# A change to a kernel

A Trainium2 kernel in raw Bass. Each change is traced through the code before it is run; then its result is given, and at the end why.

## The inputs

From the reference program:

~~~python
kernel_name = 'mk_conv_attn_hybrid_d4_conv_nchw96_3a7fa9'
~~~

The reference program's inputs, by name, type and shape:

~~~text
x: float32 [64, 96, 28, 28]
L0_conv_r_w1: float32 [24, 96]
L0_conv_r_b1: float32 [24]
L0_conv_r_w2: float32 [4, 24]
L0_conv_r_b2: float32 [4]
L0_conv_exp_w: float32 [576, 96]
L0_conv_bn1_g: float32 [576]
L0_conv_bn1_b: float32 [576]
L0_conv_bn1_m: float32 [576]
L0_conv_bn1_v: float32 [576]
L0_conv_dw_w: float32 [4, 576, 5, 5]
L0_conv_bn2_g: float32 [576]
L0_conv_bn2_b: float32 [576]
L0_conv_bn2_m: float32 [576]
L0_conv_bn2_v: float32 [576]
L0_conv_se_w1: float32 [24, 576]
L0_conv_se_b1: float32 [24]
L0_conv_se_w2: float32 [576, 24]
L0_conv_se_b2: float32 [576]
L0_conv_pw_w: float32 [4, 96, 576]
L0_conv_bn3_g: float32 [96]
L0_conv_bn3_b: float32 [96]
L0_conv_bn3_m: float32 [96]
L0_conv_bn3_v: float32 [96]
L1_conv_W_in: float32 [96, 384]
L1_conv_b_in: float32 [384]
L1_conv_w_dw: float32 [192, 1, 3, 3]
L1_conv_b_dw: float32 [192]
L1_conv_A_log: float32 [768, 16]
L1_conv_Dp: float32 [768]
L1_conv_W_x: float32 [768, 38]
L1_conv_W_delta: float32 [6, 768]
L1_conv_b_delta: float32 [768]
L1_conv_ln_g: float32 [192]
L1_conv_ln_b: float32 [192]
L1_conv_W_out: float32 [192, 96]
L2_attn_w1: float32 [192, 96]
L2_attn_bn1_gamma: float32 [192]
L2_attn_bn1_beta: float32 [192]
L2_attn_bn1_mean: float32 [192]
L2_attn_bn1_var: float32 [192]
L2_attn_r: float32 [192, 192]
L2_attn_i: float32 [192, 192]
L2_attn_rb: float32 [192]
L2_attn_ib: float32 [192]
L2_attn_w2: float32 [96, 192]
L2_attn_bn2_gamma: float32 [96]
L2_attn_bn2_beta: float32 [96]
L2_attn_bn2_mean: float32 [96]
L2_attn_bn2_var: float32 [96]
L2_ffn_W1: float32 [384, 96]
L2_ffn_b1: float32 [384]
L2_ffn_W2: float32 [96, 384]
L2_ffn_b2: float32 [96]
L3_attn_Wqkv: float32 [96, 288]
L3_attn_bqkv: float32 [288]
L3_attn_Wff: float32 [96, 96]
L3_attn_bff: float32 [96]
L3_ffn_W1: float32 [384, 96]
L3_ffn_b1: float32 [384]
L3_ffn_W2: float32 [96, 384]
L3_ffn_b2: float32 [96]
~~~

## The kernel

This version passes the check below. Parts that the changes do not touch are left out, as marked.

~~~python
import concourse.bass as bass
from concourse import mybir
from contextlib import ExitStack
F32 = mybir.dt.float32
F16 = mybir.dt.float16
F8 = mybir.dt.float8e5
ALU = mybir.AluOpType
ACT = mybir.ActivationFunctionType
C = 96
HW = 28
L = HW * HW
HALF = L // 2
E = 4
HID = 6 * C
T0 = 6
G = 4
GC = C // G
KT = 5
KP = KT * GC
TAPS = T0 * KT * G
M0 = HID // 64
RHID = 24
D2 = 192
NS = 16
S3 = D2 // 64
IMAGES = M0 + S3
DR = 6
NK = 6
DECAYS = 2
PRODS = 2
STATES = 4
BSLOTS = 4
SLOTS = 2
PAIRS = [(s, m, r) for s in range(S3) for m in range(NS // 2) for r in range(2)]
NP = len(PAIRS)
NU = 2 * NP
TURNS = NP // 2
GROUP = NP // S3
HH = 192
FT = 99
FQ = 4
FN = FQ * FT
HFF = 384
PW = 32
PIX = PW * PW
HROWS = 14 * PW
SETUP_LINKS = 51
LEAD_LINKS = 4
TAIL_LINKS = 2
DVE_LINKS = LEAD_LINKS + TAIL_LINKS
TK = 112
NT = L // TK
class Signal:
    def __init__(self, sem, per, first=0):
        self.sem, self.per, self.first = sem, per, first
    def at(self, i, count=None):
        return i * self.per + self.first + (self.per if count is None else count)
def later(i):
    return not (isinstance(i, int) and i == 0)
END = 1000
LOG_EXP = "natural_log_exp_and_others"
MIXER_AT, FFN_AT, ATTN_AT = 12, (58, 84), 70
def slot(k):
    return 2 * k - 0.9
NEAR = 2
SECOND = 1.2
CONVS = (("expand", 0), ("expand", 1), ("expand", 2), ("expand", 3), ("conv", 0, 0), ("conv", 0, 1), ("conv", 1, 0), ("expand", 4), ("conv", 1, 1),
         ("conv", 2, 0), ("expand", 5), ("conv", 2, 1), ("expand", 6), ("conv", 3, 0), ("expand", 7), ("conv", 3, 1), ("expand", 8),
         ("conv", 4, 0), ("conv", 4, 1), ("conv", 5, 0), ("conv", 5, 1))
CONV_SLOTS = (1, 2, 3, 4, 6, 7, 9, 10, 11, 13, 14, 15, 16, 17, 18, 19, 20, 21, 23, 24, 26)
HEAD = {name: slot(k) for name, k in zip(CONVS, CONV_SLOTS)}
HEAD.update({("hidden",): 53.1, ("gate",): 55.1, ("point", 0): 58.1, ("point", 1): 60.3, ("group",): 63.1,
             ("proj", 0): 67.1, ("proj", 1): 69.1, ("proj", 2): 71.1, ("conv3", 0): 73.1, ("conv3", 1): 75.1, ("conv3", 2): 77.1,
             ("dbl",): 81.1, ("delta", 0, 0): 84.3, ("delta", 0, 1): 85.1, ("delta", 1, 0): 87.1, ("delta", 1, 1): 89.1,
             ("mix", 0): 91.1, ("mix", 1): 93.1})
FAR = {("delta", m, h): slot(k) + SECOND * h for m, k in ((2, 8), (3, 12), (4, 22), (5, 25)) for h in range(2)}
AT = {**HEAD, **FAR}
READ_AT = {name: at + (2.4 if name[0] in ("conv", "conv3", "mix") else 1.8) for name, at in HEAD.items()}
READ_AT.update({("hidden",): 54.5, ("gate",): 56.5, ("dbl",): 83.9, ("delta", 0, 0): 86.0, ("delta", 0, 1): 87.0, ("delta", 1, 0): 89.0, ("delta", 1, 1): 91.0})
READ_AT.update({("delta", m, h): AT["delta", m, 0] + (1.4, 1.8)[h] for m in range(NEAR, NK) for h in range(2)})
LOG_AT = {0: (87.6, 88.6, 91.0), 1: (91.6, 92.6, 94.0)}
LOG_AT.update({m: (AT["delta", m, 0] + 3.4, AT["delta", m, 0] + 5.4, AT["delta", m, 0] + 6.9) for m in range(NEAR, NK)})
KERNEL_AT = ((3, 5), (7, 9), (17, 19), (25, 27), (33, 35), (41, 43))
def in_order(places):
    return {name: n for n, name in enumerate(sorted(places, key=places.get))}
FIRST, LOOP, LAST = 0, 1, 2
ORDER = [in_order({("first mix", 0): -2.0, ("first mix", 1): -1.0, **HEAD}), in_order(AT), in_order(FAR)]
def rounds_before(span):
    stage, p = span
    return 0 if stage == FIRST else len(ORDER[FIRST]) + p * len(ORDER[LOOP])
def bank(span, *name):
    return rounds_before(span) + ORDER[span[0]][name] + 1
def go_on(steps, at):
    while steps and min(s.at for s in steps) <= at:
        min(steps, key=lambda s: s.at).next()
class Beside:
    def __init__(self, steps):
        self.steps, self.at = steps, -END
        self.next()
    def next(self):
        self.at = next(self.steps, END + 1)
class Chain:
    def __init__(self, eng, sem, per):
        self.eng, self.sem, self.per, self.at, self.base = eng, sem, per, 0, 0
    def link(self, ins, alone=None):
        self.at += 1
        ins.then_inc(self.sem, 1)
        value = self.base + self.at
        self.eng.wait_ge(self.sem, value)
        if alone is not None:
            alone()
def build(nc, NB, A):
    ctx = ExitStack()
    with ctx:
        def sb(name, shape, dt=F32):
            return ctx.enter_context(nc.sbuf_tensor(name, shape, dt))
        def ps(name, cols):
            return ctx.enter_context(nc.psum_tensor(name, [128, cols], F32))
        def sig(name, per=1, first=0):
            return Signal(ctx.enter_context(nc.semaphore(name)), per, first)
        Y = ps("scan_sum", 512)
        S = ps("state_sum", 1024)
        DP = ps("decay_even", 1024)
        TT = ps("pair", 1024)
        P = ps("bank", 512)
        T = [TT[:, 0:512], TT[:, 512:1024]]
# ... lines 127 to 232 left out
        bc_dram = nc.dram_tensor("bc_rows", [NB, 1 + 2 * NS, L], F32).ap()
        x1_dram = nc.dram_tensor("x1_kept", [NB, C, L], F32).ap()
        hid_dram = nc.dram_tensor("expanded_images", [HID, PIX], F32).ap()
        xx_dram = nc.dram_tensor("conv_in_images", [D2, PIX], F32).ap()
# ... lines 237 to 253 left out
        even_r, odd_r = sig("even_decay", NP), sig("odd_decay", NP)
        drive_r, state_r, folded, prod_r, summed = (sig("drive_ready", NU), sig("state_ready", NU), sig("states_folded", NP),
                                                    sig("prod_ready", NP), sig("summed", NP))
        y_r, xs_r = sig("y_ready", S3), sig("xn_again")
# ... lines 258 to 276 left out
        def param(dst, src):
            loads.append((dst, src))
        def bc(ap, p):
            return ap.partition_broadcast(p)
# ... lines 281 to 305 left out
        PARAMS = 16 * len(loads)
        xg = A["x"].rearrange("b c l -> c b l")
        PG = min(4, NB)
# ... lines 309 to 314 left out
        def decay_of(j):
            return decay[:, j // 2 % DECAYS, :] if j % 2 else DP[:, 0:L]
        def u_of(m):
            return xc[m // 2][:, :] if m % 2 == 0 else xc[m // 2][:, ::-1]
        def rows_in(t, h):
            return rep_in[t % 2][h], 16 * KT * (t // 2 + 1)
        def rows3_in(s):
            return rep3_in[s % 2], 96 * (s // 2 + 1)
        def image_out(c):
            return image_st[c % 2], 32 * (c // 2 + 1)
        def sample_of(t, i):
            return t[i, :, :] if isinstance(i, int) else t[bass.ds(i, 1), :, :].rearrange("b c l -> (b c) l")
        @block.sync
        def _(sp):
            def alone():
                sp.sem_inc(sp_go.sem, 1)
# ... lines 331 to 344 left out
            def load_x(i):
                src = sample_of(A["x"], i)
                if later(i):
                    sp.wait_ge(x1_st.sem, x1_st.at(i, 0))
                sp.dma_start(xin[:, :], src).then_inc(x_in.sem, 16)
            def load_x1(i):
                src = sample_of(x1_dram, i)
                if later(i):
                    sp.wait_ge(x2_r.sem, x2_r.at(i, 0))
                else:
                    sp.wait_ge(x1_st.sem, x1_st.at(0))
                sp.dma_start(x1[:, :], src).then_inc(x1_in.sem, 16)
            def row(i, n, p):
                t = bc_dram[i, 1 + n, :] if isinstance(i, int) else bc_dram[bass.ds(i, 1), 1 + n, :].rearrange("b l -> (b l)")
                return t.partition_broadcast(p)
            def load_b(b, src):
                sp.dma_start(Bb[:, b % BSLOTS, :], src).then_inc(b_ld[b % BSLOTS].sem, 16)
            def pair_rows(i, q):
                return [row(i, NS + 2 * (q % (NS // 2)) + e, 64) for e in range(2)]
            def load_c(q, pair):
                for e, src in enumerate(pair):
                    sp.dma_start(Cb[64 * e:64 * e + 64, q % SLOTS, :], src).then_inc(c_ld[q % SLOTS].sem, 16)
            def inputs(i, ahead):
                yield 0.0
                if ahead:
                    load_x(i + 1)
                yield 20.0
                load_x1(i)
            def b_rows(i, ahead):
                for b in range(BSLOTS, 2 * TURNS + (BSLOTS if ahead else 0)):
                    q, e = divmod(b - BSLOTS, 2)
                    yield 4 * q + 1.9 + 0.8 * e
                    src = row(i if b < 2 * TURNS else i + 1, b % NS, 128)
                    if b == 2 * TURNS:
                        sp.wait_ge(bc_st.sem, bc_st.at(i + 1))
                        alone()
                    sp.wait_ge(drive_r.sem, drive_r.at(i, 4 * q + 2 + e + 1))
                    load_b(b, src)
            def c_rows(i, ahead):
                for q in range(1, TURNS + (1 if ahead else 0)):
                    yield 4 * q - 2.4 if q > 1 else 2.0
                    pair = pair_rows(i if q < TURNS else i + 1, q)
                    if q > 1:
                        sp.wait_ge(prod_r.sem, prod_r.at(i, 2 * q - 2))
                    elif later(i):
                        sp.wait_ge(prod_r.sem, prod_r.at(i, 0))
                    load_c(q, pair)
            def images(i, span):
                for c in range(IMAGES):
                    name = ("expand", c) if c < M0 else ("proj", c - M0)
                    t, row0 = (hid_dram, 64 * c) if c < M0 else (xx_dram, 64 * (c - M0))
                    yield READ_AT[name] + 0.5
                    sp.wait_ge(bank_read.sem, bank(span, *name))
                    for h in range(2):
                        sp.dma_start(t[row0:row0 + 64, 2 * PW + HROWS * h:2 * PW + HROWS * h + HROWS],
                                     image[64 * h:64 * h + 64, c % 2, :]).then_inc(image_st[c % 2].sem, 16)
            def shifted(i, span, h):
                for t in range(T0):
# ... lines 403 to 407 left out
                    for c in range(first, last + 1):
                        stored, count = image_out(c)
                        sp.wait_ge(stored.sem, stored.at(i, count))
                        alone()
                    if t == 0 and not later(i):
                        sp.wait_ge(s_border.sem, 16 * 2 * IMAGES)
                    loaded, _ = rows_in(t, h)
# ... lines 415 to 417 left out
            def shifted3(i, span):
                for s in range(S3):
                    yield max(READ_AT["proj", s] + 2.0, AT["conv3", s - 2] + 1.6 if s >= 2 else 0.0)
                    sp.wait_ge(bank_filled.sem, bank(span, "conv", T0 - 1, s) if s < 2 else bank(span, "conv3", s - 2))
                    alone()
                    stored, count = image_out(M0 + s)
                    sp.wait_ge(stored.sem, stored.at(i, count))
                    loaded, _ = rows3_in(s)
                    for h in range(2):
                        for dy in range(3):
                            src = xx_dram[64 * s:64 * s + 64, PW * (14 * h + 1 + dy):PW * (14 * h + 1 + dy) + HROWS].rearrange("(g c) l -> c g l", g=2)
                            sp.dma_start(rep[32 * dy:32 * dy + 32, s % 2, 2 * h:2 * h + 2, :], src).then_inc(loaded.sem, 16)
            def experts(span):
                yield AT["point", 1] + 3.0
                sp.wait_ge(bank_filled.sem, bank(span, "point", 1))
                sp.dma_start(pww, A["pww"]).then_inc(stack_in.sem, 16)
                yield AT["proj", 2] + 2.0
                sp.wait_ge(bank_filled.sem, bank(span, "proj", 2))
                sp.dma_start(dww, A["dww"]).then_inc(stack_in.sem, 16)
            def lead(i, span):
                return [Beside(images(i, span)), Beside(shifted(i, span, 0)), Beside(shifted(i, span, 1)), Beside(shifted3(i, span)),
                        Beside(experts(span))]
            def period(i, ahead):
                loaders = [Beside(inputs(i, ahead)), Beside(b_rows(i, ahead)), Beside(c_rows(i, ahead))]
                go_on(loaders + (lead(i + 1, (LOOP, i)) if ahead else []), END)
            def store(i):
                sp.wait_ge(o_r.sem, o_r.at(i))
                sp.dma_start(sample_of(A["out"], i), t2[:, :]).then_inc(out_st.sem, 16)
            sp.wait_ge(s_prep.sem, 2)
            load_x(0)
            go_on(lead(0, (FIRST, 0)), END)
            sp.wait_ge(bc_st.sem, bc_st.at(0))
            for b in range(BSLOTS):
# ... lines 451 to 461 left out
        def _(pe):
            def alone():
                pe.sem_inc(pe_go.sem, 1)
            def mm(out, lhsT, rhs, start=True, stop=True):
                return pe.matmul(out, lhsT, rhs, start=start, stop=stop)
# ... lines 467 to 473 left out
            def half(t, h):
                return t[:, h * HALF:(h + 1) * HALF]
            def expand(i, span, c):
                yield AT["expand", c]
                pe.wait_ge(bank_read.sem, bank(span, "expand", c) - 1)
                if c == 0:
                    pe.wait_ge(x_in.sem, x_in.at(i))
                for h in range(2):
                    last = mm(P[64 * h:64 * h + 64, 0:HALF], expT[:, 64 * c:64 * c + 64], half(xin, h))
                last.then_inc(bank_filled.sem, 1)
            def conv(i, span, t, h):
                for dx, wait in enumerate((0.0, 0.3, 0.6, 1.2, 1.5)):
                    yield AT["conv", t, h] + wait
                    if dx == 0:
                        pe.wait_ge(bank_read.sem, bank(span, "conv", t, h) - 1)
                        loaded, count = rows_in(t, h)
                        pe.wait_ge(loaded.sem, loaded.at(i, count))
                        pe.wait_ge(taps_r.sem, taps_r.at(i, 2 * t + 2))
                    for g in range(G):
                        src = rep[0:KP, h, g, :].rearrange("p (y x) -> p y x", x=PW)[:, :, dx:dx + HW]
                        last = mm(P[32 * g:32 * g + 32, 0:HALF], taps[:, t % 2, G * dx + g, :], src, start=dx == 0, stop=dx == KT - 1)
                last.then_inc(bank_filled.sem, 1)
# ... lines 496 to 535 left out
            def pre(i, span):
# ... lines 537 to 565 left out
                last.then_inc(bank_filled.sem, 1)
                yield from steps(i, span, 0, NEAR)
            def steps(i, span, first, end):
                for m in range(first, end):
                    for h in range(2):
                        yield AT["delta", m, h]
                        pe.wait_ge(bank_read.sem, bank(span, "delta", m, h) - 1)
                        mm(P[:, 0:HALF], wdl[64 * h:64 * h + DR, m, :], dbl[64 * h:64 * h + DR, :]).then_inc(bank_filled.sem, 1)
            def scan(i, *between):
                for p in range(NP):
                    pe.wait_ge(state_r.sem, state_r.at(i, 2 * p + 2))
                    if p >= 1 or later(i):
                        pe.wait_ge(prod_r.sem, prod_r.at(i, p))
                    for h in range(2):
                        for e in range(2):
                            j = 2 * p + e
                            last = mm(S[64 * e:64 * e + 64, 512 * h:512 * h + HALF], fold[:, :], half(state[:, j % STATES, :], h))
                    last.then_inc(folded.sem, 1)
                    go_on(between, 2 * p + 2)
                    if p >= 1:
                        summation(i, p - 1)
                    elif later(i):
                        summation(i - 1, NP - 1)
                    go_on(between, 2 * p + 3)
                go_on(between, END)
            def summation(i, p):
                s, m, r = PAIRS[p]
                if p % GROUP == 0:
                    if s >= 1 or later(i):
                        pe.wait_ge(y_r.sem, y_r.at(i, s))
                    pe.wait_ge(xc_in.sem, xc_in.at(i))
# ... lines 597 to 603 left out
            def over_channels(out, t):
                for b in range(S3):
                    last = mm(out[:, 0:HALF], mean192[:, :], t[b], start=b == 0, stop=b == S3 - 1)
                return last
            def gate(i, b):
                for h in range(2):
                    last = mm(T[1][64 * h:64 * h + 64, 0:HALF], winz[:, b, :], xs[:, h * HALF:(h + 1) * HALF])
                last.then_inc(z_mm1.sem, 1)
# ... lines 612 to 642 left out
            def norm(i, at, n, read, counts):
                yield at
                for h in range(2):
                    pe.wait_ge(read.sem, read.at(i, counts[h]))
                    mm(T[h][0:C, 0:HALF], less96[:, :], t2[:, h * HALF:(h + 1) * HALF]).then_inc(lm.sem, 1)
                yield at + 2
                for h in range(2):
                    pe.wait_ge(lq.sem, lq.at(i, 2 * n + h + 1))
                    mm(T[h][0:C, 0:HALF], mean96[:, :], w[1][0:C, h * HALF:(h + 1) * HALF]).then_inc(lv.sem, 1)
# ... lines 652 to 737 left out
                    yield ATTN_AT + 13
                    pe.wait_ge(sm_r.sem, sm_r.at(i, 5))
                    mm(T[h][0:C, 0:HALF], zz[:, :], xa[:, h * HALF:(h + 1) * HALF], stop=False)
                    mm(T[h][0:C, 0:HALF], ident[0:C, 0:C], t2[:, h * HALF:(h + 1) * HALF], start=False).then_inc(a_mm.sem, 1)
            def tail(i):
                yield from post(i)
                yield from mixer(i)
                yield from ffn(i, 0, FFN_AT[0])
                yield from attention(i)
                yield from ffn(i, 1, FFN_AT[1])
            def lead(i, span):
                yield from head(i, span)
                yield from pre(i, span)
            def ahead(i, span):
                return Beside(lead(i, span)), Beside(mix(i + 1, span))
            go_on([Beside(mix(0, (FIRST, 0), True))], END)
            go_on(list(ahead(0, (FIRST, 0))), END)
            scan(0, Beside(steps(0, (LOOP, 0), NEAR, NK)), *ahead(1, (LOOP, 0)))
            with pe.Fori(1, NB - 1) as i:
                scan(i, Beside(tail(i - 1)), Beside(steps(i, (LOOP, i), NEAR, NK)), *ahead(i + 1, (LOOP, i)))
            scan(NB - 1, Beside(tail(NB - 2)), Beside(steps(NB - 1, (LAST, NB - 1), NEAR, NK)))
            summation(NB - 1, NP - 1)
            go_on([Beside(tail(NB - 1))], END)
        def two(t, rows=128):
            return t.rearrange("p (h c) -> p h c", h=2)
        def banks(t, rows=128):
            return t[0:rows, :].rearrange("p (h c) -> p h c", h=2)[:, :, 0:HALF]
        @block.scalar
        def _(act):
            chain = Chain(act, act_s.sem, 1)
            table = [None]
            def exponentials():
                if table[0] != LOG_EXP:
                    act.preload_act_table_set(LOG_EXP)
                table[0] = LOG_EXP
            def ac(out, in_, f, bias=0.0, scale=1.0, **more):
                if f in (ACT.Silu, ACT.Sigmoid, ACT.Sqrt):
                    table[0] = f
                return act.activation(out, in_, f, bias=bias, scale=scale, **more)
            act.wait_ge(s_par.sem, PARAMS)
            act.wait_ge(s_const.sem, 1)
            ac(bn1[:, 3, :], bn1[:, 3, :], ACT.Sqrt, bias=eps[:, 0:1])
            ac(bn2[:, 3, :], bn2[:, 3, :], ACT.Sqrt, bias=eps[:, 0:1])
            ac(bn3[:, 3, :], bn3[:, 3, :], ACT.Sqrt, bias=eps[0:C, 0:1])
            ac(bn5[:, 3, :], bn5[:, 3, :], ACT.Sqrt, bias=eps[0:C, 1:2])
            ac(bnr[:, 3, :], bnr[:, 3, :], ACT.Sqrt, bias=eps[0:C + 1, 1:2])
            ac(alog[:, :, :], alog[:, :, :], ACT.Exp).then_inc(s_prea.sem, 1)
            act.wait_ge(s_prep.sem, 1)
            ac(hdn, P[0:RHID, 0:NB], ACT.Relu, bias=rb1[:, :], scale=1.0 / L).then_inc(s_prea.sem, 1)
            act.wait_ge(s_setup.sem, 2)
            ac(le, lg, ACT.Exp).then_inc(s_prea.sem, 1)
            act.wait_ge(s_setup.sem, 3)
            act.wait_ge(s_cpool.sem, 1)
            def inside(c):
                return image[:, c % 2, :].rearrange("p (y x) -> p y x", x=PW)[:, :, 2:2 + HW]
            def rows_of(t):
                return t[:, 0:HALF].rearrange("p (y x) -> p y x", x=HW)
            def stored(i, c):
                last, count = image_out(c)
                if c >= 2 or later(i):
                    act.wait_ge(last.sem, last.at(i, count - 32))
            def expanded(i, span, c):
                yield READ_AT["expand", c]
                act.wait_ge(bank_filled.sem, bank(span, "expand", c))
                stored(i, c)
                ac(inside(c), rows_of(P), ACT.Silu, bias=bn1[:, 1, c:c + 1], scale=bn1[:, 0, c:c + 1]).then_inc(bank_read.sem, 1)
            def convolved(i, span, t, h):
                yield READ_AT["conv", t, h]
                m = 2 * t + h
                act.wait_ge(bank_filled.sem, bank(span, "conv", t, h))
                ac(dwo[:, m, :], P[:, 0:HALF], ACT.Silu, bias=bn2[:, 1, t:t + 1], scale=bn2[:, 0, t:t + 1],
                   accum_out=ssum[:, m:m + 1]).then_inc(bank_read.sem, 1)
            def shares(i):
                yield AT["mix", 0] - 4
                act.wait_ge(rwc_r.sem, rwc_r.at(i))
                for e in range(E):
                    ac(share[:, e, :], ident[:, :], ACT.Copy, scale=rwc[:, e:e + 1]).then_inc(share_r.sem, 1)
            def mixed(span, first=False):
                names = [("first mix" if first else "mix", n) for n in range(2)]
                yield READ_AT["mix", 0]
                act.wait_ge(bank_filled.sem, bank(span, *names[0]))
                ac(kern[:, :], P[0:KP, 0:TAPS], ACT.Copy)
                ac(pwm[:, 0:288], P[:, TAPS:TAPS + 288], ACT.Copy).then_inc(bank_read.sem, 1)
                yield READ_AT["mix", 1]
                act.wait_ge(bank_filled.sem, bank(span, *names[1]))
                ac(pwm[:, 288:576], P[:, 0:288], ACT.Copy).then_inc(bank_read.sem, 1)
            def head(i, span):
                for name in CONVS:
                    yield from expanded(i, span, name[1]) if name[0] == "expand" else convolved(i, span, *name[1:])
                yield READ_AT["hidden",]
                act.wait_ge(bank_filled.sem, bank(span, "hidden"))
                ac(zse[32:32 + RHID, :], P[32:32 + RHID, 0:1], ACT.Silu, bias=seb1[32:32 + RHID, :], scale=1.0 / L).then_inc(bank_read.sem, 1)
                yield READ_AT["gate",]
                act.wait_ge(bank_filled.sem, bank(span, "gate"))
                ac(sc[:, :], P[:, 0:T0], ACT.Sigmoid).then_inc(bank_read.sem, 1)
                ac(xin[:, :], xin[:, :], ACT.Identity, bias=bn3[:, 1, :]).then_inc(xb_r.sem, 1)
            def pre(i, span):
                yield 66.5
                exponentials()
                act.wait_ge(g_var.sem, g_var.at(i))
                ac(gst[:, 6:7], gst[:, 6:7], ACT.Ln, bias=eps[0:C, 1:2]).then_inc(g_log.sem, 1)
                act.wait_ge(g_log.sem, g_log.at(i))
                ac(gst[:, 6:7], gst[:, 6:7], ACT.Exp, scale=-0.5).then_inc(g_rs.sem, 1)
                act.wait_ge(g_rs.sem, g_rs.at(i))
                ac(gst[:, 7:8], gst[:, 7:8], ACT.Copy, scale=gst[:, 6:7]).then_inc(g_sh.sem, 1)
                act.wait_ge(g_sh.sem, g_sh.at(i))
                ac(xn1, xin[:, :], ACT.Identity, bias=gst[:, 7:8], scale=gst[:, 6:7]).then_inc(xn1_r.sem, 1)
                act.wait_ge(xn1_r.sem, xn1_r.at(i))
                act.dma_start(sample_of(x1_dram, i), xin[:, :]).then_inc(x1_st.sem, 16)
                for s in range(S3):
                    yield READ_AT["proj", s]
                    act.wait_ge(bank_filled.sem, bank(span, "proj", s))
                    stored(i, M0 + s)
                    ac(inside(M0 + s), rows_of(P), ACT.Identity, bias=b_in[:, s:s + 1]).then_inc(bank_read.sem, 1)
                for s in range(S3):
                    yield READ_AT["conv3", s]
                    act.wait_ge(bank_filled.sem, bank(span, "conv3", s))
                    if later(i):
                        act.wait_ge(summed.sem, summed.at(i - 1, GROUP * s + 1))
                    for h in range(2):
                        rows, cols = slice(64 * h, 64 * h + 64), slice(HALF * h, HALF * h + HALF)
                        last = ac(xc[s][rows, cols], P[rows, 0:HALF], ACT.Silu, bias=b3[rows, s:s + 1])
                    last.then_inc(bank_read.sem, 1)
                    act.wait_ge(bank_read.sem, bank(span, "conv3", s))
                    for h in range(2):
                        rows, other, cols = slice(64 * h, 64 * h + 64), slice(64 - 64 * h, 128 - 64 * h), slice(HALF * h, HALF * h + HALF)
                        act.dma_start(xc[s][other, cols], xc[s][rows, cols]).then_inc(xc_in.sem, 16)
                yield READ_AT["dbl",]
                act.wait_ge(bank_filled.sem, bank(span, "dbl"))
                ac(dbl, P[0:64 + DR + 2 * NS, 0:HALF], ACT.Copy).then_inc(bank_read.sem, 1)
                act.wait_ge(bank_read.sem, bank(span, "dbl"))
                for h in range(2):
                    act.dma_start(sample_of(bc_dram[:, 1:, h * HALF:(h + 1) * HALF], i), dbl[64 * h + DR:64 * h + DR + 2 * NS, :]).then_inc(bc_st.sem, 16)
            def positive(i, span, first, end):
                for m in range(first, end):
                    for h in range(2):
                        yield READ_AT["delta", m, h]
                        if h == 0 and m == 0 and later(i):
                            act.wait_ge(drive_r.sem, drive_r.at(i - 1, 2 * GROUP))
                        elif h == 0 and m == NEAR and later(i):
                            act.wait_ge(drive_r.sem, drive_r.at(i, 0))
                        cols = slice(h * HALF, (h + 1) * HALF)
                        act.wait_ge(bank_filled.sem, bank(span, "delta", m, h))
                        ac(delta[:, m, cols], P[:, 0:HALF], ACT.Relu, bias=bdl[:, m:m + 1])
                        ac(du[:, m, cols], P[:, 0:HALF], ACT.Abs, bias=bdl[:, m:m + 1]).then_inc(bank_read.sem, 1)
            def log_exp(i, span, m):
                yield LOG_AT[m][0]
                exponentials()
                act.wait_ge(bank_read.sem, bank(span, "delta", m, 1))
                ac(du[:, m, :], du[:, m, :], ACT.Exp, scale=-1.0).then_inc(dl_e.sem, 1)
            def log_of(i, m):
                yield LOG_AT[m][1]
                exponentials()
                act.wait_ge(dl_e.sem, dl_e.at(i, m + 1))
                ac(du[:, m, :], du[:, m, :], ACT.Ln, bias=eps[:, 3:4]).then_inc(dl_l.sem, 1)
            def logs(i, span):
                yield from log_exp(i, span, 0)
                yield from log_exp(i, span, 1)
                yield from log_of(i, 0)
                yield from log_of(i, 1)
            def far_logs(i, span):
                for m in range(NEAR, NK):
                    yield from log_exp(i, span, m)
                    yield from log_of(i, m)
            def decaying(i, j):
                s, m, r = PAIRS[j // 2]
                k, n = 2 * s + r, 2 * m + j % 2
                exponentials()
                if m == 0:
                    act.wait_ge(dl_r.sem, dl_r.at(i, k + 1))
                back, signal = (2 * DECAYS, odd_r) if j % 2 else (2, even_r)
                if j >= back or later(i):
                    act.wait_ge(state_r.sem, state_r.at(i, j - back + 1))
                ac(decay_of(j), delta[:, k, :], ACT.Exp, scale=alog[:, k, n:n + 1]).then_inc(signal.sem, 1)
            def scan(i, ahead, *between):
                for j in range(2, NU + 2 if ahead else NU, 2):
                    for n in (j + 1, j):
                        if n < NU:
                            decaying(i, n)
                        else:
                            decaying(i + 1, n - NU)
                        go_on(between, j - 2 if n > j else j - 1)
                go_on(between, END)
            def kept(i):
                for s in range(2):
                    yield 2 * GROUP * (s + 1) + 3.5
                    if later(i):
                        act.wait_ge(yc_r.sem, yc_r.at(i - 1))
                    act.wait_ge(summed.sem, summed.at(i, GROUP * (s + 1)))
                    ac(yk[:, s, :], Y[:, 0:HALF], ACT.Copy).then_inc(y_r.sem, 1)
            def post(i):
                yield 0.4
                act.wait_ge(x1_in.sem, x1_in.at(i))
                act.wait_ge(gk_r.sem, gk_r.at(i, 2))
                ac(xs, x1[:, :], ACT.Identity, bias=gk[:, 1:2], scale=gk[:, 0:1]).then_inc(xs_r.sem, 1)
                yield 2.5
                act.wait_ge(summed.sem, summed.at(i))
                ac(y[:, 2, :], Y[:, 0:HALF], ACT.Copy).then_inc(y_r.sem, 1)
                yield from gating(i, 0)
                yield 5.5
                act.wait_ge(yc_r.sem, yc_r.at(i))
                ac(sq, y, ACT.Square).then_inc(sq1_r.sem, 1)
                yield from gating(i, 1)
                yield 6.5
                exponentials()
                act.wait_ge(v1_mm.sem, v1_mm.at(i))
                ac(r192, T[0][:, 0:HALF], ACT.Ln, bias=eps[:, 1:2]).then_inc(ln1_l.sem, 1)
                act.wait_ge(ln1_l.sem, ln1_l.at(i))
                ac(r192, r192, ACT.Exp, scale=-0.5).then_inc(r1_r.sem, 1)
                yield from gating(i, 2)
                yield 11.5
                act.wait_ge(o1_mm.sem, o1_mm.at(i))
                act.wait_ge(out_st.sem, out_st.at(i, 0))
                ac(two(t2[:, :]), banks(TT, C), ACT.Copy).then_inc(x2_r.sem, 1)
            def gating(i, b):
                yield 3.6 + 2 * b
                act.wait_ge(z_mm1.sem, z_mm1.at(i, b + 1))
                ac(sz[:, b, :], T[1][:, 0:HALF], ACT.Silu, bias=b_z[:, b:b + 1]).then_inc(sz_r.sem, 1)
            def norm(i, at, n):
                yield at + 0.5
                cols = [slice(h * HALF, (h + 1) * HALF) for h in range(2)]
                for h in range(2):
                    act.wait_ge(lm.sem, lm.at(i, 2 * n + h + 1))
                    ac(w[0][0:C, cols[h]], T[h][0:C, 0:HALF], ACT.Copy)
                    ac(w[1][0:C, cols[h]], T[h][0:C, 0:HALF], ACT.Square).then_inc(lq.sem, 1)
                yield at + 2.5
                exponentials()
                for h in range(2):
                    act.wait_ge(lv.sem, lv.at(i, 2 * n + h + 1))
                    ac(w[1][0:C, cols[h]], T[h][0:C, 0:HALF], ACT.Ln, bias=eps[0:C, 1:2]).then_inc(ll.sem, 1)
                for h in range(2):
                    act.wait_ge(ll.sem, ll.at(i, 2 * n + h + 1))
                    ac(w[1][0:C, cols[h]], w[1][0:C, cols[h]], ACT.Exp, scale=-0.5).then_inc(lr.sem, 1)
            def mixer(i):
                yield from norm(i, MIXER_AT, 0)
                yield 16.5
                act.wait_ge(ln_r.sem, ln_r.at(i, 1))
                ac(w[2][0:C + 1, 0:1], xa[:, 0:1], ACT.Copy)
                ac(w[2][0:C + 1, 1:FN], xa[:, L - 1:L - FN:-1], ACT.Copy).then_inc(rev_r.sem, 1)
                for p in range(2):
                    yield 18.5 + 2 * p
                    for b in range(2):
                        act.wait_ge(hf_mm.sem, hf_mm.at(i, 2 * p + b + 1))
                        ac(w[3 + b][0:FT, 2 * HH * p:2 * HH * (p + 1)], T[b][0:FT, 0:2 * HH], ACT.Relu).then_inc(hf_r.sem, 1)
                yield 41.5
                act.wait_ge(s_r.sem, s_r.at(i))
                ac(w[4][0:FT, 0:FQ * HH], w[4][0:FT, 0:FQ * HH], ACT.Relu).then_inc(rl_r.sem, 1)
                ac(w[5][0:FT, 0:FQ * HH], w[5][0:FT, 0:FQ * HH], ACT.Relu).then_inc(rl_r.sem, 1)
                yield 43.5
                act.wait_ge(pe_r.sem, pe_r.at(i))
                ac(w[5][0:C, :], t2[:, :], ACT.Identity, bias=bn5[:, 1, :]).then_inc(t2b_r.sem, 1)
                for m in range(2):
# ... lines 990 to 1024 left out
            def tail(i):
                yield from post(i)
                yield from mixer(i)
                yield from ffn(i, 0, FFN_AT[0])
                yield from attention(i)
                yield from ffn(i, 1, FFN_AT[1])
            def lead(i, span):
                yield from head(i, span)
                yield from pre(i, span)
                yield from positive(i, span, 0, NEAR)
            def stacks(i, span):
                yield from shares(i)
                yield from mixed(span)
            def ahead(i, span):
                return Beside(lead(i, span)), Beside(logs(i, span))
            def far(i, span):
                return Beside(kept(i)), Beside(positive(i, span, NEAR, NK)), Beside(far_logs(i, span))
            go_on([Beside(shares(0))], END)
            go_on([Beside(mixed((FIRST, 0), True))], END)
            go_on([*ahead(0, (FIRST, 0)), Beside(stacks(1, (FIRST, 0)))], END)
            decaying(0, 0)
            decaying(0, 1)
            scan(0, True, *far(0, (LOOP, 0)), *ahead(1, (LOOP, 0)), Beside(stacks(2, (LOOP, 0))))
            with act.Fori(1, NB - 1) as i:
                table[0] = None
                scan(i, True, Beside(tail(i - 1)), *far(i, (LOOP, i)), *ahead(i + 1, (LOOP, i)), Beside(stacks(i + 2, (LOOP, i))))
            table[0] = None
            scan(NB - 1, False, Beside(tail(NB - 2)), *far(NB - 1, (LAST, NB - 1)))
            go_on([Beside(tail(NB - 1))], END)
        @block.vector
        def _(v):
            chain = Chain(v, dve_s.sem, DVE_LINKS)
            def alone():
                v.sem_inc(dve_go.sem, 1)
            link = chain.link
            def tt(out, a, b, op):
                return v.tensor_tensor(out, a, b, op)
            def wide(t, q):
                return t[:, :].unsqueeze(1).to_broadcast([FT, q, HH])
# ... lines 1064 to 1095 left out
            def fold_norm(t, rows):
                link(v.reciprocal(t[0:rows, 3, :], t[0:rows, 3, :]))
                link(tt(t[0:rows, 0, :], t[0:rows, 0, :], t[0:rows, 3, :], ALU.mult))
                link(tt(t[0:rows, 2, :], t[0:rows, 2, :], t[0:rows, 0, :], ALU.mult))
                link(tt(t[0:rows, 1, :], t[0:rows, 1, :], t[0:rows, 2, :], ALU.subtract))
# ... lines 1101 to 1120 left out
            def shares(i):
                yield AT["mix", 0] - 6
                v.tensor_copy(rwc[:, :], rw[:, i, :] if isinstance(i, int) else
                              rw[:, bass.ds(i, 1), :].rearrange("p b e -> p (b e)")).then_inc(rwc_r.sem, 1)
# ... lines 1125 to 1141 left out
                v.scalar_tensor_tensor(gst[:, 1:2], gst[:, 4:5], gst[:, 4:5], gst[:, 5:6], ALU.mult, ALU.add).then_inc(g_in.sem, 1)
            def pre(i, span):
                yield 65
                if later(i):
                    v.wait_ge(g_sh.sem, g_sh.at(i, 0))
                v.tensor_copy(gk[:, :], gst[:, 6:8]).then_inc(gk_r.sem, 1)
                v.wait_ge(bank_filled.sem, bank(span, "group"))
                v.tensor_copy(gst[:, 2:4], P[0:C, 0:2]).then_inc(bank_read.sem, 1)
                v.wait_ge(bank_read.sem, bank(span, "group"))
                link(tt(gst[:, 6:7], gst[:, 2:3], gst[:, 2:3], ALU.mult))
                v.tensor_scalar(gst[:, 7:8], gst[:, 2:3], -1.0, None, ALU.mult)
                tt(gst[:, 6:7], gst[:, 3:4], gst[:, 6:7], ALU.subtract).then_inc(g_var.sem, 1)
            def steps(i, first, end):
                for m in range(first, end):
                    yield LOG_AT[m][2]
                    v.wait_ge(dl_l.sem, dl_l.at(i, m + 1))
                    tt(delta[:, m, :], delta[:, m, :], du[:, m, :], ALU.add).then_inc(dl_r.sem, 1)
                    v.wait_ge(xc_in.sem, xc_in.at(i))
                    v.wait_ge(dl_r.sem, dl_r.at(i, m + 1))
                    tt(du[:, m, :], delta[:, m, :], u_of(m), ALU.mult).then_inc(du_r.sem, 1)
            def scan(i, ahead, *between):
                def product(i, p):
                    q = p // 2
                    v.wait_ge(c_ld[q % SLOTS].sem, c_ld[q % SLOTS].at(i, 32 * (q // SLOTS + 1)))
                    v.wait_ge(folded.sem, folded.at(i, p + 1))
                    if p >= PRODS or later(i):
                        v.wait_ge(summed.sem, summed.at(i, p - PRODS + 1))
                    tt(two(prod[:, p % PRODS, :]), banks(S), two(Cb[:, q % SLOTS, :]), ALU.mult).then_inc(prod_r.sem, 1)
                def driving(i, j):
                    s, m, r = PAIRS[j // 2]
                    b = 2 * (j // 4) + j % 2
                    v.wait_ge(b_ld[b % BSLOTS].sem, b_ld[b % BSLOTS].at(i, 16 * (b // BSLOTS + 1)))
                    if m == 0:
                        v.wait_ge(du_r.sem, du_r.at(i, 2 * s + r + 1))
                    if j >= 2 or later(i):
                        v.wait_ge(state_r.sem, state_r.at(i, j - 1))
                    tt(drive[:, j % 2, :], du[:, 2 * s + r, :], Bb[:, b % BSLOTS, :], ALU.mult).then_inc(drive_r.sem, 1)
                def scanning(j):
                    if j % 2 == 0:
                        v.wait_ge(even_r.sem, even_r.at(i, j // 2 + 1))
                    else:
                        v.wait_ge(odd_r.sem, odd_r.at(i, j // 2 + 1))
                    v.wait_ge(drive_r.sem, drive_r.at(i, j + 1))
                    v.tensor_tensor_scan(state[:, j % STATES, :], decay_of(j), drive[:, j % 2, :], 0.0,
                                         ALU.mult, ALU.add).then_inc(state_r.sem, 1)
                if i is None:
                    product(NB - 1, NP - 1)
                    return
                if not later(i):
                    driving(i, 0)
                for p in range(NP):
                    scanning(2 * p)
                    go_on(between, 2 * p)
                    scanning(2 * p + 1)
                    if p < NP - 1:
                        driving(i, 2 * p + 2)
                    elif ahead:
                        driving(i + 1, 0)
                    if p >= 1:
                        product(i, p - 1)
                    elif later(i):
                        product(i - 1, NP - 1)
                    go_on(between, 2 * p + 1)
                go_on(between, END)
            def post(i):
                yield 4
                v.wait_ge(m1_mm.sem, m1_mm.at(i))
                tt(y[:, 2, :], y[:, 2, :], T[0][:, 0:HALF], ALU.subtract)
                tt(y[:, 0:2, :], yk[:, :, :], T[0][:, 0:HALF].unsqueeze(1).to_broadcast([128, 2, HALF]), ALU.subtract).then_inc(yc_r.sem, 1)
                yield 8
                v.wait_ge(r1_r.sem, r1_r.at(i))
                v.wait_ge(yc_r.sem, yc_r.at(i))
                for b in range(S3):
                    v.scalar_tensor_tensor(y[:, b, :], y[:, b, :], ln_g[:, b:b + 1], r192, ALU.mult, ALU.mult).then_inc(yg_r.sem, 1)
                yield 9
                for b in range(S3):
                    v.wait_ge(sz_r.sem, sz_r.at(i, b + 1))
                    v.wait_ge(yg_r.sem, yg_r.at(i, b + 1))
                    v.scalar_tensor_tensor(y[:, b, :], y[:, b, :], ln_b[:, b:b + 1], sz[:, b, :], ALU.add, ALU.mult).then_inc(yn_r.sem, 1)
            def norm(i, at, n, out, **more):
                yield at + 3
                v.wait_ge(lr.sem, lr.at(i, 2 * n + 2))
                alone()
                v.tensor_tensor(out, w[0][0:C, :], w[1][0:C, :], ALU.mult, **more).then_inc(ln_r.sem, 1)
            def mixer(i):
                yield MIXER_AT
                v.wait_ge(x2_r.sem, x2_r.at(i))
                yield from norm(i, MIXER_AT, 0, xa[0:C, :])
                yield 22
                v.wait_ge(hf_r.sem, hf_r.at(i))
                tt(he, f4(3), f4(4), ALU.add).then_inc(fold_r.sem, 1)
                tt(ho, f4(3), f4(4), ALU.subtract).then_inc(fold_r.sem, 1)
                for p in range(2):
                    cols = slice(2 * p, 2 * p + 2)
# ... lines 1236 to 1304 left out
            def f4(n):
                return w[n][0:FT, 0:FQ * HH].rearrange("p (q c) -> p q c", q=FQ)
            def fl(n):
                return w[n][0:FT, 0:FQ * HH]
            def tail(i):
                yield from post(i)
                yield from mixer(i)
                yield FFN_AT[0]
                v.wait_ge(t3_r.sem, t3_r.at(i))
                yield from ffn(i, 0, FFN_AT[0])
                yield from attention(i)
                yield FFN_AT[1]
                v.wait_ge(a_r.sem, a_r.at(i))
                yield from ffn(i, 1, FFN_AT[1])
            def lead(i, span):
                yield from head(i, span)
                yield from pre(i, span)
                yield from steps(i, 0, NEAR)
            assert chain.at == SETUP_LINKS, chain.at
            go_on([Beside(shares(0))], END)
            go_on([Beside(lead(0, (FIRST, 0))), Beside(shares(1))], END)
            scan(0, True, Beside(steps(0, NEAR, NK)), Beside(lead(1, (LOOP, 0))), Beside(shares(2)))
            done = SETUP_LINKS + 2 * LEAD_LINKS
            assert chain.at == done, chain.at
            with v.Fori(1, NB - 1) as i:
                chain.base, chain.at = done - DVE_LINKS + i * DVE_LINKS, 0
                scan(i, True, Beside(tail(i - 1)), Beside(steps(i, NEAR, NK)), Beside(lead(i + 1, (LOOP, i))), Beside(shares(i + 2)))
                assert chain.at == DVE_LINKS, chain.at
            chain.base, chain.at = done + (NB - 2) * DVE_LINKS, 0
            scan(NB - 1, False, Beside(tail(NB - 2)), Beside(steps(NB - 1, NEAR, NK)))
            scan(None, False)
            v.wait_ge(xs_r.sem, xs_r.at(NB - 2))
            v.tensor_copy(gk[:, :], gst[:, 6:8]).then_inc(gk_r.sem, 1)
            go_on([Beside(tail(NB - 1))], END)
        @block.gpsimd
        def _(pool):
            def alone():
                pool.sem_inc(pool_go.sem, 1)
            pool.memset(image[:, :, :], 0.0).then_inc(s_cpool.sem, 1)
            pool.wait_ge(s_par.sem, PARAMS)
            def lead(i, span):
                for t in range(T0):
                    for part in range(2):
                        yield KERNEL_AT[t][part]
                        if part == 0:
                            if t >= 2:
                                pool.wait_ge(bank_filled.sem, bank(span, "conv", t - 2, 1))
                            elif t == 0:
                                pool.wait_ge(bank_read.sem, rounds_before(span) if span[0] != FIRST else 2)
                            alone()
                        n = KT * G // 2
                        cols = slice(n * part, n * part + n)
                        values = kern[:, t * KT * G + n * part:t * KT * G + n * part + n]
                        pool.tensor_tensor(taps[:, t % 2, cols, :], values.unsqueeze(2).to_broadcast([KP, n, 32]),
                                           cmask[:, :].unsqueeze(1).to_broadcast([KP, n, 32]), ALU.mult).then_inc(taps_r.sem, 1)
            def driving(i, j):
                s, m, r = PAIRS[j // 2]
                b = 2 * (j // 4) + j % 2
                pool.wait_ge(b_ld[b % BSLOTS].sem, b_ld[b % BSLOTS].at(i, 16 * (b // BSLOTS + 1)))
                if m == 0:
                    pool.wait_ge(du_r.sem, du_r.at(i, 2 * s + r + 1))
                pool.wait_ge(drive_r.sem, drive_r.at(i, j))
                pool.tensor_tensor(drive[:, j % 2, :], du[:, 2 * s + r, :], Bb[:, b % BSLOTS, :], ALU.mult).then_inc(drive_r.sem, 1)
            def scan(i, *between):
                for j in range(1, NU, 2):
                    driving(i, j)
                    go_on(between, j)
                go_on(between, END)
            go_on([Beside(lead(0, (FIRST, 0)))], END)
            scan(0, Beside(lead(1, (LOOP, 0))))
            with pool.Fori(1, NB - 1) as i:
                scan(i, Beside(lead(i + 1, (LOOP, i))))
            scan(NB - 1)
def lay_out(p, NB):
    import numpy as np
    f = {k: np.asarray(v) for k, v in p.items()}
    a = {}
    a["x"] = f["x"].reshape(NB, C, L)
    chunk = np.array([[64 * m + p % 64 for m in range(M0)] for p in range(128)])
    held = (np.arange(128) % 32 < GC)[:, None] & np.ones((1, T0), bool)
    tile = np.where(held, np.array([[C * t + GC * (p // 32) + p % 32 for t in range(T0)] for p in range(128)]), 0)
    bn = lambda n: np.stack([f[n + "_" + s] for s in ("g", "b", "m", "v")])
    a["expT"] = f["L0_conv_exp_w"].T
    dw = f["L0_conv_dw_w"].reshape(E, T0, G, GC, KT, KT)
    a["dww"] = dw.transpose(4, 3, 0, 1, 5, 2).reshape(KP, E, TAPS)
    a["cmask"] = np.arange(KP)[:, None] % GC == np.arange(32)[None]
    a["pww"] = np.where(held, f["L0_conv_pw_w"][:, :, tile], 0).transpose(2, 0, 3, 1).reshape(128, E, T0 * C)
    a["seT1"] = np.where(held, f["L0_conv_se_w1"][:, tile], 0).transpose(1, 2, 0)
    a["seT2"] = np.where(held[:, :, None], f["L0_conv_se_w2"][tile], 0).transpose(2, 1, 0)
    a["seb1"], a["seb2"] = f["L0_conv_se_b1"][:, None], np.where(held, f["L0_conv_se_b2"][tile], 0)
    a["bn1"] = bn("L0_conv_bn1")[:, chunk].transpose(1, 0, 2)
    a["bn2"] = np.where(held, bn("L0_conv_bn2")[:, tile], np.array([1, 0, 0, 1])[:, None, None]).transpose(1, 0, 2)
    a["bn3"] = bn("L0_conv_bn3").T[:, :, None]
    a["rT1"], a["rT2"] = f["L0_conv_r_w1"].T, f["L0_conv_r_w2"].T
    a["rb1"], a["rb2"] = f["L0_conv_r_b1"][:, None], f["L0_conv_r_b2"]
    a["bn3"] = bn("L0_conv_bn3").T[:, :, None]
    third = np.array([[64 * s + p % 64 for s in range(S3)] for p in range(128)])
    a["win"], a["b_in"] = f["L1_conv_W_in"][:, :D2].reshape(C, S3, 64), f["L1_conv_b_in"][third]
# ... lines 1403 to 1440 left out
def kernel(**inputs):
    import numpy as np
    import concourse.bacc as bacc
    from concourse.bass_utils import run_bass_kernel_spmd
    n_samples = np.asarray(inputs["x"]).shape[0]
    nc = bacc.Bacc("TRN2", target_bir_lowering=False, num_devices=1)
    arrays = {f"in_{name}": a for name, a in lay_out(inputs, n_samples).items()}
    args = {name[3:]: nc.dram_tensor(name, a.shape, F32, kind="ExternalInput").ap() for name, a in arrays.items()}
    args["out"] = nc.dram_tensor("out_dram", (n_samples, C, L), F32, kind="ExternalOutput").ap()
    build(nc, n_samples, args)
    r = run_bass_kernel_spmd(nc, [arrays], core_ids=[0])
    return np.asarray(r.results[0]["out_dram"]).reshape(n_samples, C, HW, HW)
~~~

## The check

Each version is built for the chip and then run in the instruction-level simulator with its race detector on. The run must end, and the outputs must be finite and agree with the reference within bounds. A version can fail by a data race, a semaphore race, a deadlock, NaN or inf, wrong values, a read of memory that it has not written, or a refusal by the build. The simulator fills memory that was never written with NaN and refuses most reads of bytes that still belong to an earlier tile.

## Change 1, to the kernel above

~~~diff
--- before.py
+++ after.py
@@ -59,6 +59,7 @@
     return not (isinstance(i, int) and i == 0)
 END = 1000
 LOG_EXP = "natural_log_exp_and_others"
+SILU = "silu_and_others"
 MIXER_AT, FFN_AT, ATTN_AT = 12, (58, 84), 70
 def slot(k):
     return 2 * k - 0.9
@@ -770,8 +771,12 @@
                 if table[0] != LOG_EXP:
                     act.preload_act_table_set(LOG_EXP)
                 table[0] = LOG_EXP
+            def gates():
+                if table[0] != SILU:
+                    act.preload_act_table_set(SILU)
+                table[0] = SILU
             def ac(out, in_, f, bias=0.0, scale=1.0, **more):
-                if f in (ACT.Silu, ACT.Sigmoid, ACT.Sqrt):
+                if f in (ACT.Sigmoid, ACT.Sqrt):
                     table[0] = f
                 return act.activation(out, in_, f, bias=bias, scale=scale, **more)
             act.wait_ge(s_par.sem, PARAMS)
@@ -798,12 +803,14 @@
                     act.wait_ge(last.sem, last.at(i, count - 32))
             def expanded(i, span, c):
                 yield READ_AT["expand", c]
+                gates()
                 act.wait_ge(bank_filled.sem, bank(span, "expand", c))
                 stored(i, c)
                 ac(inside(c), rows_of(P), ACT.Silu, bias=bn1[:, 1, c:c + 1], scale=bn1[:, 0, c:c + 1]).then_inc(bank_read.sem, 1)
             def convolved(i, span, t, h):
                 yield READ_AT["conv", t, h]
                 m = 2 * t + h
+                gates()
                 act.wait_ge(bank_filled.sem, bank(span, "conv", t, h))
                 ac(dwo[:, m, :], P[:, 0:HALF], ACT.Silu, bias=bn2[:, 1, t:t + 1], scale=bn2[:, 0, t:t + 1],
                    accum_out=ssum[:, m:m + 1]).then_inc(bank_read.sem, 1)
@@ -825,6 +832,7 @@
                 for name in CONVS:
                     yield from expanded(i, span, name[1]) if name[0] == "expand" else convolved(i, span, *name[1:])
                 yield READ_AT["hidden",]
+                gates()
                 act.wait_ge(bank_filled.sem, bank(span, "hidden"))
                 ac(zse[32:32 + RHID, :], P[32:32 + RHID, 0:1], ACT.Silu, bias=seb1[32:32 + RHID, :], scale=1.0 / L).then_inc(bank_read.sem, 1)
                 yield READ_AT["gate",]
@@ -851,6 +859,7 @@
                     ac(inside(M0 + s), rows_of(P), ACT.Identity, bias=b_in[:, s:s + 1]).then_inc(bank_read.sem, 1)
                 for s in range(S3):
                     yield READ_AT["conv3", s]
+                    gates()
                     act.wait_ge(bank_filled.sem, bank(span, "conv3", s))
                     if later(i):
                         act.wait_ge(summed.sem, summed.at(i - 1, GROUP * s + 1))
@@ -891,10 +900,9 @@
                 act.wait_ge(dl_e.sem, dl_e.at(i, m + 1))
                 ac(du[:, m, :], du[:, m, :], ACT.Ln, bias=eps[:, 3:4]).then_inc(dl_l.sem, 1)
             def logs(i, span):
-                yield from log_exp(i, span, 0)
-                yield from log_exp(i, span, 1)
-                yield from log_of(i, 0)
-                yield from log_of(i, 1)
+                for m in range(NEAR):
+                    yield from log_exp(i, span, m)
+                    yield from log_of(i, m)
             def far_logs(i, span):
                 for m in range(NEAR, NK):
                     yield from log_exp(i, span, m)
@@ -911,12 +919,12 @@
                 ac(decay_of(j), delta[:, k, :], ACT.Exp, scale=alog[:, k, n:n + 1]).then_inc(signal.sem, 1)
             def scan(i, ahead, *between):
                 for j in range(2, NU + 2 if ahead else NU, 2):
-                    for n in (j + 1, j):
+                    for n in (j, j + 1):
                         if n < NU:
                             decaying(i, n)
                         else:
                             decaying(i + 1, n - NU)
-                        go_on(between, j - 2 if n > j else j - 1)
+                        go_on(between, j - 1.5 if n == j else j - 1)
                 go_on(between, END)
             def kept(i):
                 for s in range(2):
@@ -951,6 +959,7 @@
                 ac(two(t2[:, :]), banks(TT, C), ACT.Copy).then_inc(x2_r.sem, 1)
             def gating(i, b):
                 yield 3.6 + 2 * b
+                gates()
                 act.wait_ge(z_mm1.sem, z_mm1.at(i, b + 1))
                 ac(sz[:, b, :], T[1][:, 0:HALF], ACT.Silu, bias=b_z[:, b:b + 1]).then_inc(sz_r.sem, 1)
             def norm(i, at, n):
@@ -1174,6 +1183,7 @@
                     if m == 0:
                         v.wait_ge(du_r.sem, du_r.at(i, 2 * s + r + 1))
                     if j >= 2 or later(i):
+                        v.wait_ge(drive_r.sem, drive_r.at(i, j))
                         v.wait_ge(state_r.sem, state_r.at(i, j - 1))
                     tt(drive[:, j % 2, :], du[:, 2 * s + r, :], Bb[:, b % BSLOTS, :], ALU.mult).then_inc(drive_r.sem, 1)
                 def scanning(j):
@@ -1192,11 +1202,11 @@
                 for p in range(NP):
                     scanning(2 * p)
                     go_on(between, 2 * p)
-                    scanning(2 * p + 1)
                     if p < NP - 1:
                         driving(i, 2 * p + 2)
                     elif ahead:
                         driving(i + 1, 0)
+                    scanning(2 * p + 1)
                     if p >= 1:
                         product(i, p - 1)
                     elif later(i):
@@ -1364,6 +1374,8 @@
                 if m == 0:
                     pool.wait_ge(du_r.sem, du_r.at(i, 2 * s + r + 1))
                 pool.wait_ge(drive_r.sem, drive_r.at(i, j))
+                if j >= 2 or later(i):
+                    pool.wait_ge(state_r.sem, state_r.at(i, j - 1))
                 pool.tensor_tensor(drive[:, j % 2, :], du[:, 2 * s + r, :], Bb[:, b % BSLOTS, :], ALU.mult).then_inc(drive_r.sem, 1)
             def scan(i, *between):
                 for j in range(1, NU, 2):
~~~

### Trace

1. The hunks, in order.
- New string `SILU = "silu_and_others"`.
- New `gates()`, which preloads that set when `table[0]` differs; `ac` no longer records `Silu` in `table[0]`.
- `gates()` is added in `expanded`, `convolved`, `head` (hidden), the conv3 part of `pre`, and `gating`.
- `logs` becomes exp 0, ln 0, exp 1, ln 1 (buffer `du`, semaphores `dl_e`, `dl_l`).
- ACT `scan` issues decay j before j+1, with `go_on` at j-1.5 and j-1 (`DP`, `decay`, `even_r`, `odd_r`).
- Vector `driving` gains `drive_r.at(i, j)`.
- Vector `scan` issues `driving(2p+2)` ahead of `scanning(2p+1)`.
- Pool `driving` gains `state_r.at(i, j - 1)`.

2. Constants: S3=3, NS=16, so NP=48 and NU=96. `at(i,n)` is 96i+n for `drive_r` and `state_r`.

3. Table sets. Every printed `ACT.Silu` (expand, conv, hidden, conv3, gating) has `gates()` ahead of it in the same step with no yield between. Could a Silu be followed by Exp under a stale record? `gates` writes SILU to `table[0]`, so the next `exponentials()` sees a difference and reloads; `decaying`, `log_exp`, `log_of` and the norms in `pre`, `post` and `norm` call it. In `head`, `Sigmoid` still records itself. At the loop entry `table[0] = None` forces a load on every trip. The Trainium skill, in its ScalarE page, says that the back end puts a load before any activation that needs one, and that copy, identity, relu and abs are filler in every set. A stale record in the omitted attention or ffn lines would therefore cost a load, not a value. Those lines are left out.

4. Is the set name legal? The skill's list of sets is partial and ends in other anchors; it neither names nor denies `silu_and_others`. Its form matches `exp_and_others`, and the call is the one already used for LOG_EXP. A small risk of refusal remains.

5. `logs`. `log_exp(0)` at 87.6 waits for `bank_read` of delta(0,1), read at 87.0. `log_of(0)` at 88.6 waits `dl_e.at(i,1)`; only exp 0 has been issued for this sample, so one increment meets it. `log_exp(1)` at 91.6 follows `positive` at 91.0. Vector step 0 at 91.0 needs `dl_l.at(i,1)`, now issued at 88.6; step 1 at 94.0 needs the one from 92.6. Columns m of `du` are distinct, so moving ln 0 before `positive` of m=1 touches no shared bytes.

6. Vector drive slots. Trip p=0, i=0: scan 0 waits `drive_r`>=1, then driving(2) waits `drive_r`>=2 (pool's drive 1) and `state_r`>=1 (scan 0, last reader of slot 0). Then scan 1 waits `drive_r`>=2. Could driving(2) now overwrite drive slot 0 under a live read? `state_r.at(i, j - 1)` closes it. Trip p=20: driving(42) waits 42 drives and 41 scans, that is scans 0 to 40. Last trip p=47: driving(i+1,0) waits 96(i+1) drives and `state_r` 96(i+1)-1, scans 0 to 94; slot 0 was last read by scan 94.

7. Pool. Drive j into slot 1 must follow scan j-2. Drive 1 with i=0 has no predecessor. Drive 3 waits `state_r`>=2, scans 0 and 1. Drive 95 waits 94, scans to 93. Drive 1 of sample i waits 96i, every scan of i-1, scan 95 included. Formerly this order came through the place of vector's driving; it is now explicit.

8. Can different increments meet a `drive_r` wait? Vector's even drive j waits for j, pool's odd drive j waits for j, so the two engines alternate strictly. The load waits in `b_rows` (`4q + 2 + e + 1`) keep their meaning: value 3 means drives 0, 1, 2, the last use of B slot 0 by j=2.

9. Cycle between vector and pool? Pool drive 2p+1 needs vector drive 2p and scan 2p-1; both are issued before vector's driving(2p+2) waits for drive 2p+1. No cycle. At p=47 driving(i+1,0) needs B row 0 of the next sample, which sync loads at 89.9 after `bc_st` (ACT, 83.9) and `drive_r` 91; and `du_r.at(i+1,1)`, issued by step 0 at 91. Both precede scan 95. For k=2, driving(32) at p=15 comes after `go_on` 30, with step 2 at 22.0; driving(34) at p=16 comes after 32, with step 3 at 30.0.

10. ACT decays. Even decay j goes to `DP` and waits `state_r` j-1, scan j-2, the last reader of both PSUM banks. Odd decay uses two SBUF slots and waits scan j-4. The guards do not depend on the swapped order. At j=96: decaying(i+1,0) waits scans to 94 and `dl_r` 1; decaying(i+1,1) waits scans to 93, and slot 0 was last read by scan 93.

11. Does the even decay first make a cycle? Decay j waits scan j-2, which vector issues after its `go_on` j-3. ACT by then has issued every item up to j-3, from the previous `go_on(j-1)`. The items up to j-1.5 now stand before decay j+1. Such an item may need vector's steps up to j-1, which come after scan j-1; decay j-1 was issued in the previous trip. Middle check: `kept` at 35.5 runs at j=38, after decay 38 and before decay 39. It waits `summed` 16, which needs product(15), after scan 33. Scan 36, needed by decay 38, comes after product(16), which waits `summed` 15 and `folded` 17 only; neither needs `y_r`. It closes.

12. State slots: scan 2p overwrites the slot read by fold p-2. product(p-2) in trip p-1 waited `folded` p-1, and product still ends each trip. Scan 2p+1 is covered by the same wait. The product double buffer is untouched, and DVE link counts are unchanged because no link was added.

13. Sources of `du`: `positive` for m=0 waits for 32 drives, for m=2 for `drive_r.at(i,0)`. driving(i+1,0) issued early reads `du[0]`, already rewritten by step 0 and covered by `du_r`.

14. Weighing: the riskiest new access is vector's early write of `drive[:, 0]` in driving(2p+2), with pool's write of slot 1 beside it; `state_r.at(i, j - 1)` closes both, and `drive_r.at(i, j)` keeps the count unambiguous. The reordered decays keep their scan waits. What remains is the unconfirmed set name and the omitted attention and ffn lines. The forecast is a pass.

Verdict before the run: it passes the check (chance of passing: 86 in 100).

### Result

The version passed the check.

## Why change 1 passed

A near version failed with a semaphore race:

~~~text
SemaphoreRace: DVE (I-7916) waits for semaphore $150 drive_ready >= 2, which can be met by Pool (I-10857) (incremented it to 2) and also by DVE (I-7913) (incremented it to 3): on hardware the wait may pass after either.
~~~

From that version to this one:

~~~diff
--- before.py
+++ after.py
@@ -901,8 +901,7 @@
                 ac(du[:, m, :], du[:, m, :], ACT.Ln, bias=eps[:, 3:4]).then_inc(dl_l.sem, 1)
             def logs(i, span):
-                yield from log_exp(i, span, 0)
-                yield from log_exp(i, span, 1)
-                yield from log_of(i, 0)
-                yield from log_of(i, 1)
+                for m in range(NEAR):
+                    yield from log_exp(i, span, m)
+                    yield from log_of(i, m)
             def far_logs(i, span):
                 for m in range(NEAR, NK):
@@ -1185,4 +1184,5 @@
                         v.wait_ge(du_r.sem, du_r.at(i, 2 * s + r + 1))
                     if j >= 2 or later(i):
+                        v.wait_ge(drive_r.sem, drive_r.at(i, j))
                         v.wait_ge(state_r.sem, state_r.at(i, j - 1))
                     tt(drive[:, j % 2, :], du[:, 2 * s + r, :], Bb[:, b % BSLOTS, :], ALU.mult).then_inc(drive_r.sem, 1)
~~~

The easiest break is the new place of `driving(i, 2 * p + 2)`, ahead of `scanning(2 * p + 1)`. That scan waits `drive_r.at(i, j + 1)`, meant for Pool's odd drive. In the first trip, scan 1 waits for 2. Beyond their B rows and `du_r`, Pool's drive 1 needs `drive_r` >= 1 and vector's drive 2 needs `state_r` >= 1 from scan 0, so without a further wait either may increment first. The count of 2 could then come from vector while `drive[:, 1, :]` is unwritten.

The added `v.wait_ge(drive_r.sem, drive_r.at(i, j))` makes drive 2 wait until the count is 2, so drives alternate strictly. The near version lacked it. Its message names a DVE wait for `drive_ready >= 2` that Pool (to 2) or DVE I-7913 (to 3) can meet: likely `scanning(1)` and `driving(i, 2)`. That one wait can be met by different increments is the rule, and it comes from the message.

Before the change the scan stood first, so its own wait put Pool's increment ahead of vector's next one. Slot reuse stays guarded by `state_r.at(i, j - 1)`, now on Pool as well. The `logs` regrouping does not touch `drive_r`.

The trace in hindsight. Step 8 decided it: vector's even drive and Pool's odd drive each wait for their own index, so no count has two possible sources; steps 6, 7 and 9 add the slot guards and the missing cycle. A detail of step 11 is false. Step 11 says that product(16) waits for `summed` 15 and `folded` 17 only, but `product` also waits for `c_ld`; that load waits for `prod_r` 14, so no cycle follows and the conclusion stands. Step 4 left open whether `silu_and_others` is accepted; the pass settles that for this build. Step 3 rests partly on left-out attention and ffn lines, and the pass shows no fault there in the simulator; the chip was not run.

To carry over. When two engines increment one semaphore in turn and a producer is moved ahead of a consumer whose wait had kept the turns, check that the producer's increment is still ordered after the other engine's preceding increment, by a wait of its own or otherwise, or after the consumer's wait.
